# A change to a kernel

A Trainium2 kernel in raw Bass. Each change is traced through the code before it is run; then its result is given, and at the end why.

## The inputs

The reference program's inputs, by name, type and shape:

~~~text
x: float32 [16, 256, 256]
ctx_1024: float32 [16, 77, 256]
L0_xattn_Wq: float32 [256, 256]
L0_xattn_bq: float32 [256]
L0_xattn_Wkv: float32 [256, 512]
L0_xattn_bkv: float32 [512]
L0_xattn_Wp: float32 [256, 256]
L0_xattn_bp: float32 [256]
L0_ffn_ln_g: float32 [256]
L0_ffn_ln_b: float32 [256]
L0_ffn_router_w: float32 [256, 8]
L0_ffn_eg: float32 [8, 256]
L0_ffn_eb: float32 [8, 256]
L0_ffn_W1: float32 [8, 256, 1024]
L0_ffn_b1: float32 [8, 1024]
L0_ffn_W2: float32 [8, 256, 1024]
L0_ffn_b2: float32 [8, 1024]
L0_ffn_Wo: float32 [8, 1024, 256]
L0_ffn_bo: float32 [8, 256]
~~~

## The kernel

This version passes the check below. Parts that the changes do not touch are left out, as marked.

~~~python
from contextlib import ExitStack
import numpy as np
import concourse.bass as bass
from concourse import mybir
from concourse.alu_op_type import AluOpType as ALU
F32 = mybir.dt.float32
F32R = mybir.dt.float32r
BF16 = mybir.dt.bfloat16
I32 = mybir.dt.int32
U32 = mybir.dt.uint32
ACTF = mybir.ActivationFunctionType
AXX = mybir.AxisListType.X
P = 128
BATCH, SEQ, D = 16, 256, 256
CTX = 77
HEADS, HD = 16, 16
# ... lines 17 to 20 left out
TOKENS = BATCH * SEQ
NT = TOKENS // P
PAIRS = NT // 2
DC = D // P
HC = HIDDEN // P
HPC = HEADS // DC
HPB = HPC // 2
HALF = HPB * HD
# ... lines 29 to 96 left out
    after = j + 2 if kinds[0:2] == "HQ" else j + 1
# ... lines 98 to 151 left out
PR, ZR = 4, 5
MV = 4
SCALE = 1.0 / float(np.sqrt(HD))
FIRST_ROUND, OVERLAP = -5, NT
LAST_ROUND = NT + 8
LATE_GATES = PAIRS - 3
SCORES_OF_BATCH = 8
KEY_PIECES = 3 * HPC
def misc_turns():
    order = []
    for i in range(FIRST_ROUND, LAST_ROUND + 1):
        even, nb = i % 2 == 0, i // 2 + 1
        batch = 0 <= nb < BATCH
        uses = [("attn", i - 2)] if 0 <= i - 2 < NT else []
        uses += [("k", nb // 2)] if batch and even and nb % 2 == 0 else []
        uses += [("v", nb)] if batch and even else []
        uses += [("q", nb)] if batch and not even else []
        uses += [("logits", i - 5)] if 0 <= i - 5 < NT else []
        uses += [("proj", i - 2)] if 0 <= i - 2 < NT else []
        uses += [("place", i // 2 - 4)] if even and 0 <= i // 2 - 4 < PAIRS else []
        uses += [("xn", i + 3)] if 0 <= i + 3 < NT else []
        uses += [("xf", i - 4)] if 0 <= i - 4 < NT else []
        uses += [("rows", 0), ("rows", 1)] if i == NT - 2 else []
        order += [(i, u) for u in uses]
    turns, last, side = {}, [None, None], 0
    for i, u in order:
        side = 1 if i >= OVERLAP + LAG else 1 - side
        turns[u] = (side, last[side])
        last[side] = u
    return turns, last
def build(nc, a, out):
    with ExitStack() as ctx:
        scope = [ctx]
        def sb(name, shape, dt=F32):
            return scope[-1].enter_context(nc.sbuf_tensor(name, shape, dt))
        def sem(name):
            return ctx.enter_context(nc.semaphore(name))
        def sems(name, n):
            return [sem(f"{name}{i}") for i in range(n)]
        z_rows = nc.dram_tensor("z_rows", [EXPERTS * CAP, ZW], F32, kind="Internal").ap()
        v_flat = nc.dram_tensor("v_flat", [BATCH, KEYS, VW], F32, kind="Internal").ap()
        f_const, f_bv, f_rows, f_wk, f_wv, f_wq, f_wp, f_router = (
            sem(n) for n in ("f_const", "f_bv", "f_rows", "f_wk", "f_wv", "f_wq", "f_wp",
                             "f_router"))
        f_x, f_ctx = sems("f_x", XR), sems("f_ctx", 2)
        f_kblocks, f_vstore, f_vload = (sems(n, 2) for n in ("f_kblocks", "f_vstore", "f_vload"))
        f_x1, f_put = sems("f_x1_", 3), sems("f_put", ZR)
        f_dump, f_pad, f_scatter = sem("f_dump"), sem("f_pad"), sem("f_scatter")
        f_raw, f_whole = sems("f_raw", 3), sems("f_whole", 2)
        f_par, f_zg = sems("f_par", PR), sems("f_zg", 2)
        (bq_ready, setup_ready, half_ready, zeros_ready, ones_ready, mv_ready, blocks_ready) = (
            sem(n) for n in ("bq_ready", "setup_ready", "half_ready", "zeros_ready",
                             "ones_ready", "mv_ready", "blocks_ready"))
        (x_summed, x_var, xn_made, xb_made, x1_made, x1_summed, x1_var, y_made,
         xf_part, xf_made, xf_summed, xf_var, z_made, rstd_step, rstd_made) = (
# ... lines 207 to 215 stand in the diff
            sem(n) for n in ("k_out", "k_high", "xn_t_out", "q_out", "q_high",
                             "exp_made", "probs_t_out", "attn_t_out", "xf_t_out", "logits_out"))
        (k_mm, v_mm, xn_t_mm, q_mm, scores_mm, probs_t_mm, values_mm, attn_t_mm, proj_mm,
         xf_t_mm, logits_mm, place_mm) = (
            sem(n) for n in ("k_mm", "v_mm", "xn_t_mm", "q_mm", "scores_mm",
                             "probs_t_mm", "values_mm", "attn_t_mm", "proj_mm", "xf_t_mm",
                             "logits_mm", "place_mm"))
        (picked, chosen_made, both_made, cum_made, gap_made, gap_exp, gate_sum_made, g1_made,
         g2_made, marked, place_read, slot_made, totals_out, table_step, early_known, pads_known,
         full_known, half_known, quarter_known) = (
            sem(n) for n in ("picked", "chosen_made", "both_made", "cum_made", "gap_made",
                             "gap_exp", "gate_sum_made", "g1_made", "g2_made", "marked",
                             "place_read", "slot_made", "totals_out", "table_step",
                             "early_known", "pads_known", "full_known", "half_known",
                             "quarter_known"))
        (w_high, w_low, rows_t_mm, rows_scaled, rows_high, rows_low, gate_mm, up_mm, down_mm,
         gate_out, gate_clipped, silu_made, hid_made, hid_clipped, hid_high, hid_low, y_added,
         y_clipped, y_scaled, last_mm, last_added, last_clipped, first_found, part_gates, gate_known, token_kept) = (
            sem(n) for n in ("w_high", "w_low", "rows_t_mm", "rows_scaled", "rows_high",
                             "rows_low", "gate_mm", "up_mm", "down_mm", "gate_out",
                             "gate_clipped", "silu_made", "hid_made", "hid_clipped", "hid_high",
                             "hid_low", "y_added", "y_clipped", "y_scaled", "last_mm", "last_added", "last_clipped",
                             "first_found",
                             "part_gates", "gate_known", "token_kept"))
        banks = [ctx.enter_context(nc.psum_tensor(f"bank{i}", [P, 512], F32)) for i in range(8)]
        const = sb("const", [P, C_END])
        ident = const[:, C_IDENT:C_IDENT + P]
        iota = const[:, C_IOTA:C_IOTA + P]
        half = sb("half", [P, 3])
        no_sums = sb("no_sums", [1, EXPERTS])
        silu_loaded = sb("silu_loaded", [P, 1])
        count1 = sb("count1", [1, EXPERTS])
        count2 = sb("count2", [1, EXPERTS])
        over = sb("over", [1, EXPERTS, 16])
        (n_full1, end1, start1, taken1, halves, rest, pairs, end2, start2, taken2, left, end3,
         start3, row0, quarters, odd, end4, start4, taken4, last_row) = (
             sb(n, [1, EXPERTS]) for n in (
             "n_full1", "end1", "start1", "taken1", "halves", "rest", "pairs", "end2", "start2",
             "taken2", "left", "end3", "start3", "row0", "quarters", "odd", "end4", "start4",
             "taken4", "last_row"))
        begun = sb("begun", [1, MAX_HALF, EXPERTS])
        ended = sb("ended", [1, MAX_HALF, EXPERTS])
        row_in = sb("row_in", [1, MAX_HALF, EXPERTS])
        expert_f = sb("expert_f", [1, MAX_HALF])
        tables = {}
        for name, n in (("early", N_EARLY), ("full", N_LATE), ("half", MAX_HALF),
                        ("quarter", N_QUARTER)):
            tables[name] = (sb(f"{name}_expert", [1, n], I32), sb(f"{name}_row", [1, n], I32))
        tile_count = sb("tile_count", [1, 1], I32)
        pad_at = sb("pad_at", [1, EXPERTS], I32)
        par = [sb(f"par{i}", [P, X_END]) for i in range(PR)]
        bo_row = [sb(f"bo_row{i}", [P, D]) for i in range(PR)]
        is_first = sb("is_first", [P, 2, 4])
        gate = [sb(f"gate{i}", [P, 4]) for i in range(4)]
        token = [sb(f"token{i}", [P, 4], I32) for i in range(4)]
# ... lines 271 to 287 left out
        xn_t = [sb(f"xn_t{i}", [P, DC, SEQ]) for i in range(2)]
        q_t = sb("q_t", [P, DC, SEQ])
# ... lines 290 to 292 left out
        k_lo = [part[0][:, 2, :, :].rearrange("p c n -> p (c n)")[
            :, 0:DC * 2 * HPB * CTX].rearrange("p (m g h k) -> p m g h k", m=DC, g=2, h=HPB)
                for part in (wh, wl)]
        q_parts = [sb(f"q_parts{i}", [P, DC, 2, SEQ], F32R) for i in range(2)]
# ... lines 297 to 315 left out
        z = [sb(f"z{i}", [P, 2, ZW]) for i in range(ZR)]
# ... lines 317 to 332 left out
        both = sb("both", [P, NT, EXPERTS], BF16)
# ... lines 334 to 352 left out
        misc_read = {"attn": lambda i: (attn_t_out, i + 1),
                     "q": lambda b: (q_out, 2 * b + 2), "proj": lambda i: (x1_made, i + 1),
                     "xn": lambda i: (xn_t_out, i + 1), "logits": lambda i: (logits_out, i + 1),
                     "k": lambda b: (k_out, 2 * b + 2), "v": lambda b: (v_added, b + 1),
# ... lines 357 to 376 left out
        def puts(s, upto):
            return 64 * ((upto - s + ZR - 1) // ZR)
# ... lines 379 to 392 left out
        def sync_program(e):
# ... lines 394 to 403 left out
            def spread_keys(b):
                e.wait_ge(k_low, b // 2 + 1)
# ... lines 406 to 409 left out
                for h in range(HPC):
                    g, j = divmod(h, HPB)
                    part = slice(h * HD, (h + 1) * HD)
                    other = slice((1 - g) * HALF + j * HD, (1 - g) * HALF + (j + 1) * HD)
                    for rows_of, dst, w in ((part, k_hi, 0), (other, k_hi, 0), (part, k_lo, 1)):
                        e.dma_start(dst[b % 2][rows_of, :, g, j, :].bitcast(F32),
                                    k_parts[part, w, :, b % 2, :].bitcast(F32)).then_inc(
                                        f_kblocks[b % 2], 16)
            def store_values(b):
                e.wait_ge(v_added, b + 1)
                e.dma_start(v_flat[b].rearrange("(h k) d -> k h d", h=HEADS),
                            v_sb[b % 2][:, :, :]).then_inc(f_vstore[b % 2], 16)
            def load_values(b):
                e.wait_ge(f_vstore[b % 2], 16 * (b // 2 + 1))
                if b >= 2:
                    e.wait_ge(v_spread, 6 * (b - 1))
# ... lines 426 to 517 left out
            def wait_puts(upto):
                for s, fl in enumerate(f_put):
                    e.wait_ge(fl, puts(s, upto))
# ... lines 521 to 589 left out
                    e.wait_ge(fl, 16 * N_QUARTER)
                for s, fl in enumerate(f_par):
                    e.wait_ge(fl, 32 * ((tiles - s + PR - 1) // PR))
                for s, fl in enumerate(f_zg):
                    e.wait_ge(fl, 16 * ((tiles - s + 1) // 2))
                e.wait_ge(f_scatter, 16 * SUB0[tiles])
            for j in range(2, 4):
                tile(j)
            e.wait_ge(half_known, 1)
            count = e.value_load(tile_count[0:1, 0:1], min_val=MIN_TILES, max_val=MAX_TILES)
            tiles_from(e, 4, count, tile, ending)
        def pool_program(e):
            steps, kept = [0], [0]
            def stepped(instruction):
                steps[0] += 1
                instruction.then_inc(rstd_step, 1)
                e.wait_ge(rstd_step, steps[0])
            def make_xf(i):
                e.wait_ge(y_made, i + 1)
                if i == 0:
                    e.wait_ge(f_rows, 32)
                if i >= XFR:
                    e.wait_ge(xf_t_mm, i - XFR + 1)
                    e.wait_ge(z_made, i - XFR + 1)
                e.tensor_tensor(xf[i % XFR][:, :], y[i % 2][:, :], g_row, ALU.mult).then_inc(
                    xf_part, 1)
                e.wait_ge(xf_part, i + 1)
                e.tensor_tensor(xf[i % XFR][:, :], xf[i % XFR][:, :], b_row, ALU.add).then_inc(
                    xf_made, 1)
            def roots(r):
                q = r % MV
                if 0 <= r + 5 < NT:
                    e.wait_ge(x_var, r + 6)
                if 0 <= r - 2 < NT:
                    e.wait_ge(x1_var, r - 1)
                if 0 <= r - 4 < NT:
                    e.wait_ge(xf_var, r - 3)
                stepped(e.tensor_tensor(root[:, :], mv[:, q, :, 1], const[:, C_ADD:C_ADD + 3],
                                        ALU.add))
                stepped(e.tensor_tensor(root[:, :], root[:, :], half[:, :], ALU.pow))
                late = r - MV
                if 0 <= late + 5 < NT:
                    e.wait_ge(xn_made, late + 6)
                if 0 <= late - 2 < NT:
                    e.wait_ge(y_made, late - 1)
                if 0 <= late - 4 < NT:
                    e.wait_ge(z_made, late - 3)
                stepped(e.tensor_tensor(
                    scale[:, q, :, :], root[:, :].unsqueeze(1).broadcast_to([P, 2, 3]),
                    const[:, C_SIGN:C_SIGN + 6].rearrange("p (s k) -> p s k", s=2), ALU.mult))
                e.tensor_tensor(shift[:, q, :], mv[:, q, :, 0], scale[:, q, 1, :],
                                ALU.mult).then_inc(rstd_made, 1)
            def add_bp(i):
                if i == 0:
                    e.wait_ge(f_wp, 32)
# ... lines 645 to 650 stand in the diff
                    e.wait_ge(values_mm, 2 * b - 2)
                vm = const[:, C_VMASK:C_VMASK + KB * BLOCK_HEADS].rearrange(
                    "p (i j) -> p i j", i=KB)
                for j in range(BLOCK_HEADS):
                    for parts, lo, hi in ((P, 0, KB - 1), (TAIL, KB - 1, KB)):
                        e.tensor_tensor(
                            v_blocks[b % 2][0:parts, lo:hi, j, :], v_rep[b % 2][0:parts, lo:hi, :],
                            vm[0:parts, lo:hi, j:j + 1].broadcast_to([parts, hi - lo, VW]),
                            ALU.mult).then_inc(v_spread, 1)
            def put_rows(p):
                e.wait_ge(slot_made, p + 1)
                e.wait_ge(g2_made, min(p, LATE_GATES) + 1)
                e.wait_ge(marked, 2 * p + 2)
                e.wait_ge(z_made, 2 * p + 2)
                for t in range(2):
                    for k in range(2):
                        e.indirect_dma_start(
                            out=z_rows, out_offset=bass.IndirectOffsetOnAxis(
                                ap=slot[:, 2 * p + t, k:k + 1], axis=0),
                            in_=z[p % ZR][:, t, :], in_offset=None,
                            bounds_check=EXPERTS * CAP - 1, oob_is_err=True).then_inc(
                                f_put[p % ZR], 16)
            for i in range(2):
                for blocks in (k_hi, k_lo):
                    e.memset(blocks[i][:, :, :, :, :].bitcast(F32), 0.0).then_inc(blocks_ready, 1)
            e.memset(half[:, :], -0.5).then_inc(half_ready, 1)
            e.memset(zeros[:, :], 0.0).then_inc(zeros_ready, 1)
            for i in range(2):
                e.memset(v_sb[i][:, :, HD:VW], 1.0).then_inc(ones_ready, 1)
            e.memset(mv[:, :, :, :], 1.0).then_inc(mv_ready, 1)
            e.wait_ge(half_ready, 1)
            e.wait_ge(mv_ready, 1)
            e.wait_ge(f_const, 32)
            def keep(j):
                n, info = SUBS[j], zg[j % 2]
                e.wait_ge(f_zg[j % 2], 16 * (j // 2 + 1))
                e.wait_ge(f_par[j % PR], 32 * (j // PR + 1))
                if j >= 4:
                    e.wait_ge(f_scatter, 16 * SUB0[j - 3])
                    e.wait_ge(y_scaled, SUB0[j - 3])
                e.tensor_copy(token[j % 4][:, 0:n], info[:, 0:n, Z_TOKEN].bitcast(I32)).then_inc(
                    token_kept, 1)
                if j:
                    e.wait_ge(gate_known, j)
                e.tensor_scalar(is_first[:, 0, 0:n], info[:, 0:n, Z_FIRST],
                                par[j % PR][:, X_E:X_E + 1], None, ALU.is_equal).then_inc(
                                    first_found, 1)
                e.tensor_scalar(is_first[:, 1, 0:n], info[:, 0:n, Z_FIRST],
                                par[j % PR][:, X_E:X_E + 1], 1.0, ALU.is_equal,
                                ALU.subtract).then_inc(first_found, 1)
                e.wait_ge(first_found, 2 * j + 2)
                for k, col in enumerate((Z_G1, Z_G2)):
                    e.tensor_tensor(is_first[:, k, 0:n], is_first[:, k, 0:n], info[:, 0:n, col],
                                    ALU.mult).then_inc(part_gates, 1)
                e.wait_ge(part_gates, 2 * j + 2)
                e.tensor_tensor(gate[j % 4][:, 0:n], is_first[:, 0, 0:n], is_first[:, 1, 0:n],
                                ALU.subtract).then_inc(gate_known, 1)
            def scatter(j):
                if j == 0:
                    e.wait_ge(f_dump, 16 * (ROW_HALF // P))
                    for s, fl in enumerate(f_x1):
                        e.wait_ge(fl, 16 * ((NT - s + 2) // 3))
                e.wait_ge(token_kept, j + 1)
                for s in range(SUBS[j]):
                    e.wait_ge(y_scaled, SUB0[j] + s + 1)
                    if j and s == 0:
                        e.wait_ge(f_scatter, 16 * SUB0[j])
                    e.indirect_dma_start(
                        out=out, out_offset=bass.IndirectOffsetOnAxis(
                            ap=token[j % 4][:, s:s + 1], axis=0),
                        in_=yo[j % 2][:, s, :], in_offset=None, bounds_check=ROWS - 1,
                        oob_is_err=True, compute_op=ALU.add).then_inc(f_scatter, 16)
            for i in range(FIRST_ROUND, LAST_ROUND + 1):
                if 0 <= i - 3 < NT:
                    make_xf(i - 3)
                if i % 2 and 0 <= i // 2 + 1 < BATCH:
                    spread_values(i // 2 + 1)
                if i <= NT + 3:
# ... lines 729 to 734 stand in the diff
                if i == NT + 4:
                    put_rows(LATE_GATES - 2)
                    put_rows(LATE_GATES - 1)
                    keep(0)
            for p in range(LATE_GATES, PAIRS):
                put_rows(p)
            def tile(j, more=True):
                if more:
                    keep(j + 1)
                if j:
                    scatter(j - 1)
            def ending(tiles):
                scatter(tiles - 1)
            for j in range(2):
                tile(j)
            e.wait_ge(half_known, 1)
            count = e.value_load(tile_count[0:1, 0:1], min_val=MIN_TILES, max_val=MAX_TILES)
            tiles_from(e, 2, count, tile, ending)
        def act_program(e):
            def keys(t):
                ps = misc_of("k", t)
                e.wait_ge(k_mm, t + 1)
                if t:
                    e.wait_ge(k_low, t)
                    for fl in f_kblocks:
                        e.wait_ge(fl, 16 * KEY_PIECES * t)
                else:
                    e.wait_ge(f_const, 32)
                for m in range(DC):
                    e.activation(k_t[:, m, :, :].rearrange("p s k -> p (s k)"),
                                 ps[:, 2 * m * CTX:2 * (m + 1) * CTX], ACTF.Identity,
                                 bias=qk_bias[:, DC + m:DC + m + 1]).then_inc(k_out, 1)
                e.wait_ge(k_out, 2 * t + 2)
                e.activation(k_parts[:, 0, :, :, :], k_t[:, :, :, :], ACTF.Copy).then_inc(k_high, 1)
            def xn_t_copy(i):
                b, s = divmod(i, 2)
                e.wait_ge(xn_t_mm, i + 1)
                if b >= 2:
                    e.wait_ge(q_mm, b - 1)
                e.activation(xn_t[b % 2][:, :, s * P:(s + 1) * P],
                             misc_of("xn", i)[:, 0:DC * P].rearrange("p (c k) -> p c k", c=DC),
                             ACTF.Copy).then_inc(xn_t_out, 1)
            def queries(b):
                ps = misc_of("q", b)
# ... lines 779 to 784 stand in the diff
                    e.activation(q_t[:, m, :], ps[:, m * SEQ:(m + 1) * SEQ], ACTF.Identity,
                                 bias=bq_scaled[:, m:m + 1], scale=SCALE).then_inc(q_out, 1)
                e.wait_ge(q_out, 2 * b + 2)
                if b >= 2:
                    e.wait_ge(scores_mm, SCORES_OF_BATCH * (b - 1))
                for g in range(2):
                    part = slice(g * HALF, (g + 1) * HALF)
                    e.activation(q_parts[b % 2][part, :, g, :], q_t[part, :, :],
                                 ACTF.Copy).then_inc(q_high, 1)
            def exp_scores(i, m):
                e.wait_ge(less_max, 4 * i + 2 * m + 2)
                part = probs[i % 2][:, m * HPC:(m + 1) * HPC, :]
                e.activation(part, part, ACTF.Exp).then_inc(exp_made, 1)
            def probs_t_copy(i, g):
                ps = trans_bank[(3 * i + g) % 2]
                e.wait_ge(probs_t_mm, 3 * i + g + 1)
                if i >= 2 and g == 0:
                    e.wait_ge(values_mm, i - 1)
                k0 = 4 * g
                if g < 2:
                    e.activation(probs_t[i % 2][:, k0:k0 + 4, :],
                                 ps[:, :].rearrange("p (j k) -> p j k", k=P),
                                 ACTF.Copy).then_inc(probs_t_out, 1)
                else:
                    e.activation(probs_t[i % 2][:, k0, :], ps[:, 0:P], ACTF.Copy)
                    e.activation(probs_t[i % 2][0:TAIL, k0 + 1, :], ps[0:TAIL, P:2 * P],
                                 ACTF.Copy).then_inc(probs_t_out, 1)
            def attn_t_copy(i):
                e.wait_ge(attn_t_mm, i + 1)
                if i >= 2:
                    e.wait_ge(proj_mm, i - 1)
                e.activation(attn_t[i % 2][:, :, :],
                             misc_of("attn", i)[:, 0:DC * P].rearrange("p (c k) -> p c k", c=DC),
                             ACTF.Copy).then_inc(attn_t_out, 1)
            def xf_t_copy(i):
                e.wait_ge(xf_t_mm, i + 1)
                if i >= 2:
                    e.wait_ge(logits_mm, i - 1)
                e.activation(xf_t[i % 2][:, :, :],
                             misc_of("xf", i)[:, 0:DC * P].rearrange("p (c k) -> p c k", c=DC),
                             ACTF.Copy).then_inc(xf_t_out, 1)
            def logits_copy(i):
                e.wait_ge(logits_mm, i + 1)
                if i >= 2:
                    e.wait_ge(best_index, i - 1)
                e.activation(logits[i % 2][:, :], misc_of("logits", i)[:, 0:EXPERTS],
                             ACTF.Copy).then_inc(logits_out, 1)
            def make_xn(i):
                r, q = rstd_of(0, i)
                e.wait_ge(rstd_made, r + 6)
                if i >= 2:
                    e.wait_ge(xn_t_mm, i - 1)
                e.activation(xn[i % 2][:, :], xs[i % XR][:, :], ACTF.Identity,
                             bias=shift[:, q, 0:1], scale=scale[:, q, 0, 0:1]).then_inc(xn_made, 1)
            def make_y(i):
# ... lines 840 to 845 left out
            def make_z(i):
# ... lines 847 to 849 left out
                if p >= ZR and t == 0:
                    e.wait_ge(f_put[p % ZR], puts(p % ZR, p - ZR + 1))
                e.activation(z[p % ZR][:, t, 0:D], xf[i % XFR][:, :], ACTF.Identity,
                             bias=shift[:, q, 2:3], scale=scale[:, q, 0, 2:3]).then_inc(z_made, 1)
            def mark(p):
                e.wait_ge(picked, p + 1)
                if p >= ZR:
                    e.wait_ge(f_put[p % ZR], puts(p % ZR, p - ZR + 1))
                e.activation(z[p % ZR][:, :, Z_TOKEN].bitcast(I32),
                             const[:, C_TOKEN + 2 * p:C_TOKEN + 2 * p + 2], ACTF.Copy).then_inc(
                                 marked, 1)
                e.activation(z[p % ZR][:, :, Z_FIRST], pick[p % 2][:, :, 0], ACTF.Copy).then_inc(
                    marked, 1)
            def gate_exp(p0, p1):
                e.wait_ge(gap_made, p1)
                part = gates[:, 2 * p0:2 * p1]
                e.activation(part, part, ACTF.Exp).then_inc(gap_exp, 1)
# ... lines 867 to 982 left out
            def drain_rest(i):
# ... lines 984 to 989 left out
                if i % 2 == 0 and p < PAIRS:
                    if p < LATE_GATES:
                        gate_exp(p, p + 1)
                    if p == PAIRS - 1:
                        gate_exp(LATE_GATES, PAIRS)
                    if p in (LATE_GATES - 1, PAIRS - 1):
# ... lines 996 to 1048 left out
            for j in range(2):
                tile(j)
            e.wait_ge(half_known, 1)
            count = e.value_load(tile_count[0:1, 0:1], min_val=MIN_TILES, max_val=MAX_TILES)
            tiles_from(e, 2, count, tile, ending)
        def dve_program(e):
            steps = [0]
            def stepped(instruction):
                steps[0] += 1
                instruction.then_inc(table_step, 1)
                e.wait_ge(table_step, steps[0])
            def softmax_input(i, m):
                if m == 0 and i >= 2:
                    e.wait_ge(probs_t_mm, 3 * (i - 1))
                u0 = 4 * i + 2 * m
                for g in range(2):
                    u = u0 + g
                    hs = slice(m * HPC + g * HPB, m * HPC + (g + 1) * HPB)
                    view = score_bank[u % 3][:, 0:HPB * CTX].rearrange("p (h k) -> p h k", h=HPB)
                    e.wait_ge(scores_mm, u + 1)
                    e.tensor_reduce(maxes[i % 2][:, hs], view, AXX, ALU.max).then_inc(max_found, 1)
                for g in range(2):
                    u = u0 + g
                    hs = slice(m * HPC + g * HPB, m * HPC + (g + 1) * HPB)
                    view = score_bank[u % 3][:, 0:HPB * CTX].rearrange("p (h k) -> p h k", h=HPB)
                    e.wait_ge(max_found, u + 1)
                    e.tensor_tensor(probs[i % 2][:, hs, :], view,
                                    maxes[i % 2][:, hs].unsqueeze(2).broadcast_to([P, HPB, CTX]),
                                    ALU.subtract).then_inc(less_max, 1)
            def low_keys(t):
                e.wait_ge(k_high, t + 1)
                e.tensor_tensor(k_parts[:, 1, :, :, :], k_t[:, :, :, :],
                                k_parts[:, 0, :, :, :].bitcast(F32), ALU.subtract).then_inc(
                                    k_low, 1)
            def mv_free(r):
                if r - MV >= FIRST_ROUND:
                    e.wait_ge(rstd_made, r - MV + 6)
            def xf_sums(i):
                e.wait_ge(xf_made, i + 1)
                e.bn_stats(stats[:, 2, i % MV, :], xf[i % XFR][:, :]).then_inc(xf_summed, 1)
            def xf_variance(i):
                r, q = rstd_of(2, i)
                e.wait_ge(xf_summed, i + 1)
                mv_free(r)
                e.bn_aggr(mv[:, q, 2, :], stats[:, 2, i % MV, :]).then_inc(xf_var, 1)
            def make_x1(i):
                e.wait_ge(proj_mm, i + 1)
                e.wait_ge(xb_made, i + 1)
                if i >= 3:
                    e.wait_ge(f_x1[i % 3], 16 * (i // 3))
                    e.wait_ge(y_made, i - 2)
                e.tensor_tensor(x1[i % 3][:, :], misc_of("proj", i)[:, 0:D], xs[i % XR][:, :],
                                ALU.add).then_inc(x1_made, 1)
            def low_queries(b):
                for g in range(2):
# ... lines 1104 to 1111 stand in the diff
                e.bn_stats(stats[:, 1, i % MV, :], x1[i % 3][:, :]).then_inc(x1_summed, 1)
            def x1_variance(i):
                r, q = rstd_of(1, i)
                e.wait_ge(x1_summed, i + 1)
                mv_free(r)
                e.bn_aggr(mv[:, q, 1, :], stats[:, 1, i % MV, :]).then_inc(x1_var, 1)
            def x_sums(i):
                e.wait_ge(f_x[i % XR], 16 * (i // XR + 1))
                e.bn_stats(stats[:, 0, i % MV, :], xs[i % XR][:, :]).then_inc(x_summed, 1)
            def x_variance(i):
                r, q = rstd_of(0, i)
                e.wait_ge(x_summed, i + 1)
                mv_free(r)
                e.bn_aggr(mv[:, q, 0, :], stats[:, 0, i % MV, :]).then_inc(x_var, 1)
            def normalized(i):
                view = value_bank[:, 0:HEADS * VW].rearrange("p (h d) -> p h d", h=HEADS)
                e.wait_ge(values_mm, i + 1)
                e.reciprocal(recip[i % 2][:, :].unsqueeze(2), view[:, :, HD:VW]).then_inc(
                    recip_made, 1)
                e.wait_ge(recip_made, i + 1)
                if i >= 2:
                    e.wait_ge(attn_t_mm, i - 1)
                e.tensor_tensor(attn[i % 2][:, :].rearrange("p (h d) -> p h d", h=HEADS),
                                view[:, :, 0:HD],
                                recip[i % 2][:, :].unsqueeze(2).broadcast_to([P, HEADS, HD]),
                                ALU.mult).then_inc(attn_made, 1)
            def best_experts(i):
                p, t = divmod(i, 2)
                e.wait_ge(logits_out, i + 1)
                e.max(best[:, i, :], logits[i % 2][:, :]).then_inc(best_made, 1)
                e.wait_ge(best_made, i + 1)
                if t == 0 and p >= 2:
                    e.wait_ge(picked, p - 1)
                e.max_index(best_idx[p % 2][:, t, :], best[:, i, :], logits[i % 2][:, :]).then_inc(
                    best_index, 1)
            def add_value_bias(b):
                e.wait_ge(v_mm, b + 1)
                if b == 0:
                    e.wait_ge(f_bv, 16)
                    e.wait_ge(ones_ready, 2)
                if b >= 2:
                    e.wait_ge(f_vstore[b % 2], 16 * (b // 2))
                e.tensor_tensor(v_sb[b % 2][:, :, 0:HD],
                                misc_of("v", b)[0:CTX, 0:D].rearrange("k (h d) -> k h d", h=HEADS),
                                bv_row[0:CTX, :].rearrange("k (h d) -> k h d", h=HEADS),
                                ALU.add).then_inc(v_added, 1)
            def route(p):
                t0 = slice(2 * p, 2 * p + 2)
                if p >= 2:
                    e.wait_ge(marked, 2 * p - 2)
                e.wait_ge(best_index, 2 * p + 2)
                e.tensor_copy(pick[p % 2][:, :, :], best_idx[p % 2][:, :, 0:2]).then_inc(picked, 1)
                e.tensor_tensor(gates[:, t0], best[:, t0, 1], best[:, t0, 0],
                                ALU.subtract).then_inc(gap_made, 1)
                e.wait_ge(picked, p + 1)
# ... lines 1167 to 1198 left out
            def gate_norm(p0, p1):
                e.wait_ge(gap_exp, min(p0, LATE_GATES) + 1)
                for p in range(p0, p1):
                    if p >= ZR:
                        e.wait_ge(f_put[p % ZR], puts(p % ZR, p - ZR + 1))
                e.tensor_scalar(gate_sum[:, 2 * p0:2 * p1], gates[:, 2 * p0:2 * p1], 1.0, None,
                                ALU.add).then_inc(gate_sum_made, 1)
                e.wait_ge(gate_sum_made, min(p0, LATE_GATES) + 1)
                for p in range(p0, p1):
                    e.reciprocal(z[p % ZR][:, :, Z_G1], gate_sum[:, 2 * p:2 * p + 2]).then_inc(
                        g1_made, 1)
                for p in range(p0, p1):
                    e.wait_ge(g1_made, p + 1)
                    mul = e.tensor_tensor(z[p % ZR][:, :, Z_G2], gates[:, 2 * p:2 * p + 2],
                                          z[p % ZR][:, :, Z_G1], ALU.mult)
                mul.then_inc(g2_made, 1)
            def span(dst_n, dst_end, dst_start):
                stepped(e.tensor_tensor_scan(dst_end[:, :], dst_n[:, :], no_sums[:, :], 0.0, ALU.add,
                                             ALU.add))
                stepped(e.tensor_tensor(dst_start[:, :], dst_end[:, :], dst_n[:, :], ALU.subtract))
# ... lines 1219 to 1224 left out
            def spread_slots(n, end, start):
# ... lines 1226 to 1231 left out
                stepped(e.tensor_tensor(begun[:, 0:n, :], begun[:, 0:n, :], ended[:, 0:n, :],
                                        ALU.subtract))
# ... lines 1234 to 1264 left out
            def count_halves():
# ... lines 1266 to 1269 left out
                stepped(e.scalar_tensor_tensor(odd[:, :], halves[:, :], float(ROW_HALF),
                                               count2[:, :], ALU.mult, ALU.subtract))
                stepped(e.tensor_scalar(odd[:, :], odd[:, :], float(P), None, ALU.is_ge))
                stepped(e.scalar_tensor_tensor(quarters[:, :], halves[:, :], 2.0, odd[:, :],
                                               ALU.mult, ALU.subtract))
# ... lines 1275 to 1277 left out
                stepped(e.tensor_tensor(halves[:, :], halves[:, :], taken4[:, :], ALU.subtract))
# ... lines 1279 to 1282 left out
            def full_table():
                spread_slots(N_LATE, end2, start2)
                taken_by(taken2, N_LATE)
                stepped(e.tensor_tensor(row0[:, :], taken1[:, :], start2[:, :], ALU.subtract))
# ... lines 1287 to 1289 left out
            def half_table():
# ... lines 1291 to 1297 left out
                stepped(e.scalar_tensor_tensor(row0[:, :], taken2[:, :], 2.0, start3[:, :], ALU.mult,
                                               ALU.subtract))
# ... lines 1300 to 1322 left out
            def round_ops(i):
# ... lines 1324 to 1334 left out
                if not even and 0 <= p < PAIRS:
                    if p < LATE_GATES:
                        gate_norm(p, p + 1)
                    elif p == PAIRS - 1:
                        gate_norm(LATE_GATES, PAIRS)
# ... lines 1340 to 1376 left out
            def low_weights(j, w, c, more=True):
# ... lines 1378 to 1381 left out
                e.tensor_tensor(wl[q][:, w, c, :], raw[w][:, c, :], wh[q][:, w, c, :].bitcast(F32),
                                ALU.subtract).then_inc(w_low, 1)
            def low_rows(j):
# ... lines 1385 to 1388 left out
                e.tensor_tensor(xl[j % 2][:, :, 0:n], xa[:, :, 0:n],
                                xh[j % 2][:, :, 0:n].bitcast(F32), ALU.subtract).then_inc(
# ... lines 1391 to 1417 left out
            def low_hidden(n):
# ... lines 1419 to 1421 left out
                e.tensor_tensor(hl[n % (HR - 1)][:, :], hid[n % 3][:, :],
                                hh[n % HR][:, :].bitcast(F32), ALU.subtract).then_inc(hid_low, 1)
            def finish_tile(j):
                n = SUBS[j]
                e.wait_ge(down_mm, UNIT0[j + 1])
                if j == 1:
                    for s, fl in enumerate(f_put):
                        e.wait_ge(fl, puts(s, PAIRS))
# ... lines 1430 to 1453 left out
                at_low = rows_at(j)[3]
                for u in range(UNITS[j]):
                    n = UNIT0[j] + u
                    if more and u == at_low:
                        low_rows(j + 1)
                    if u:
                        for piece in splits(j, u - 1, more):
                            low_weights(*piece, more)
                    elif j:
                        for piece in splits(j - 1, UNITS[j - 1] - 1):
                            low_weights(*piece)
                    late(n, UNIT0[j + 1])
                    if not more and u == CLOSE_AT:
                        finish_tile(j - 1)
                        clip_out(j - 1)
                    clip_gate(n)
                    if more and u == LAG - 1 and j:
                        finish_tile(j - 1)
                    if outputs_after(j, u) is not None:
                        clip_out(outputs_after(j, u))
                    if j == 0:
                        round_ops(OVERLAP + u)
                        if u == UNITS[0] - 1:
                            count_halves()
                    if j == 1 and u == 0:
                        full_table()
                    if j == 1 and u == 2:
                        half_table()
                    if j == 2 and u == 2:
                        quarter_table()
            def ending(tiles):
                j = tiles - 1
                late(UNIT0[tiles], UNIT0[tiles])
                late(UNIT0[tiles] + 1, UNIT0[tiles])
                e.wait_ge(f_scatter, 16 * SUB0[j - 1])
                for s in range(SUBS[j]):
                    rows = yo[j % 2][:, s, :]
                    e.wait_ge(last_mm, s + 1)
                    e.tensor_tensor(rows, last_bank(j, s)[:, 0:D], bo_row[j % PR][:, :],
                                    ALU.add).then_inc(last_added, 1)
                    e.wait_ge(last_added, s + 1)
                    e.tensor_scalar(rows, rows, CLIP_OUT, -CLIP_OUT, ALU.min, ALU.max).then_inc(
                        last_clipped, 1)
            for j in range(2):
                tile(j)
            count = e.value_load(tile_count[0:1, 0:1], min_val=MIN_TILES, max_val=MAX_TILES)
            tiles_from(e, 2, count, tile, ending)
        def pe_program(e):
            def claim(name, i):
                bank, before = misc[name, i]
                if before:
                    e.wait_ge(*misc_read[before[0]](before[1]))
                return misc_bank[bank]
            def scores(i, m):
                b, s = divmod(i, 2)
# ... lines 1509 to 1514 stand in the diff
                        e.wait_ge(less_max, u0 + g - 2)
                    for k, ks in enumerate((k_hi, k_lo)):
                        mm = e.matmul(score_bank[(u0 + g) % 3][:, 0:HPB * CTX],
                                      q_parts[b % 2][:, m, g, s * P:(s + 1) * P],
                                      ks[b % 2][:, m, g, :, :].rearrange("p h k -> p (h k)"),
                                      start=(k == 0), stop=(k == 1))
                    mm.then_inc(scores_mm, 1)
            def transpose_probs(i, g):
                v = 3 * i + g
                ps = trans_bank[v % 2]
                flat = probs[i % 2][:, :, :].rearrange("p h k -> p (h k)")
                if g == 0:
                    e.wait_ge(exp_made, 2 * i + 2)
                if v >= 2:
                    e.wait_ge(probs_t_out, v - 1)
                for j, k in enumerate(range(4 * g, min(4 * g + 4, KB))):
                    size = P if k < KB - 1 else TAIL
                    mm = e.transpose(ps[0:size, j * P:(j + 1) * P], flat[:, k * P:k * P + size],
                                     ident)
                mm.then_inc(probs_t_mm, 1)
            def transpose_attn(i):
                ps = claim("attn", i)
                e.wait_ge(attn_made, i + 1)
                for c in range(DC):
                    mm = e.transpose(ps[:, c * P:(c + 1) * P], attn[i % 2][:, c * P:(c + 1) * P],
                                     ident)
                mm.then_inc(attn_t_mm, 1)
            def queries(b):
                ps = claim("q", b)
                e.wait_ge(xn_t_out, 2 * b + 2)
                if b == 0:
                    e.wait_ge(f_wq, 16)
                for m in range(DC):
                    for c in range(DC):
                        mm = e.matmul(ps[:, m * SEQ:(m + 1) * SEQ], wq[:, c, m * P:(m + 1) * P],
                                      xn_t[b % 2][:, c, :], start=(c == 0), stop=(c == DC - 1))
                mm.then_inc(q_mm, 1)
            def project(i):
                ps = claim("proj", i)
                e.wait_ge(attn_t_out, i + 1)
                if i == 0:
                    e.wait_ge(f_wp, 32)
                for c in range(DC):
                    mm = e.matmul(ps[:, 0:D], attn_t[i % 2][:, c, :], wp[:, c, :], start=(c == 0),
                                  stop=(c == DC - 1))
                mm.then_inc(proj_mm, 1)
            def transpose_xn(i):
                ps = claim("xn", i)
                e.wait_ge(xn_made, i + 1)
                for c in range(DC):
                    mm = e.transpose(ps[:, c * P:(c + 1) * P], xn[i % 2][:, c * P:(c + 1) * P],
                                     ident)
                mm.then_inc(xn_t_mm, 1)
            def twice(at, moving):
                size, n = moving.shape
# ... lines 1570 to 1574 left out
            def values(i):
                b = i // 2
                if i:
                    e.wait_ge(attn_made, i)
                if i % 2 == 0:
                    e.wait_ge(v_spread, 6 * (b + 1))
# ... lines 1581 to 1671 left out
            def round_second(i):
                if NT - 2 <= i < NT:
                    e.wait_ge(less_max, 4 * i)
# ... lines 1675 to 1692 left out
            def transpose_rows(j, cols):
                e.wait_ge(f_zg[j % 2], 16 * (j // 2 + 1))
                for c in cols:
                    if j == 0:
                        claim("rows", c)
                    elif j == 1:
                        e.wait_ge(less_max, 4 * NT)
# ... lines 1700 to 1710 left out
            def up(n, w, ps, free, done):
                j, u = UNIT_OF[n]
                cols = WIDTH if TYPES[j] == "F" else ROW_HALF
                if n == 0:
                    e.wait_ge(less_max, 4 * NT)
# ... lines 1716 to 1747 left out
            def down(n, more=True):
                j, u = UNIT_OF[n]
                q = split_before(j) % 2
                if u == 0:
                    if j:
                        e.wait_ge(y_added, YBANK0[j])
                    else:
                        e.wait_ge(attn_made, NT)
# ... lines 1756 to 1810 left out
            e.wait_ge(less_max, 4 * NT - 2)
# ... lines 1812 to 1852 left out
def kernel(**inputs):
# ... lines 1854 to 1898 left out
    return r.results[0]["out_rows"][0:TOKENS].reshape(BATCH, SEQ, D)
~~~

## The check

Each version is built for the chip and then run in the instruction-level simulator with its race detector on. The run must end, and the outputs must be finite and agree with the reference within bounds. A version can fail by a data race, a semaphore race, a deadlock, NaN or inf, wrong values, a read of memory that it has not written, or a refusal by the build. The simulator fills memory that was never written with NaN and refuses most reads of bytes that still belong to an earlier tile. The race detector takes semaphore waits and drains, with what follows from them, as order. Queue order serves between TensorE's matmuls and transposes, except in the row-tile case below; on another engine it does not order a compute instruction's write after an earlier compute instruction's read, whatever the distance. It also counts as data races, when nothing orders them, two engines on one PSUM bank and 32-partition quadrant, reads included; two matmuls from different row tiles of one tiling mode into one bank and quadrant; and two Pool instructions in which different Q7 cores both read or both write the same 16 partitions, the cores being counted from each operand's start partition. A wait on an engine's compute instruction covers its earlier compute instructions. Most reads of SBUF or PSUM bytes last written under another tensor's name are refused, padding included.

## Change 1, to the kernel above

~~~diff
--- before.py
+++ after.py
@@ -207,9 +207,9 @@
             sem(n) for n in ("x_summed", "x_var", "xn_made", "xb_made", "x1_made",
                              "x1_summed", "x1_var", "y_made", "xf_part", "xf_made",
                              "xf_summed", "xf_var", "z_made", "rstd_step", "rstd_made"))
-        (k_low, q_low, v_added, v_spread, max_found, less_max, recip_made, attn_made, best_made,
+        (k_low, q_low, q_late, v_added, v_spread, max_found, less_max, recip_made, attn_made, best_made,
          best_index) = (
-            sem(n) for n in ("k_low", "q_low", "v_added", "v_spread", "max_found", "less_max",
+            sem(n) for n in ("k_low", "q_low", "q_late", "v_added", "v_spread", "max_found", "less_max",
                              "recip_made", "attn_made", "best_made", "best_index"))
         (k_out, k_high, xn_t_out, q_out, q_high, exp_made, probs_t_out, attn_t_out,
          xf_t_out, logits_out) = (
@@ -645,6 +645,19 @@
                 e.wait_ge(xn_made, i + 1)
                 e.tensor_tensor(xs[i % XR][:, :], xs[i % XR][:, :], bp_row, ALU.add).then_inc(
                     xb_made, 1)
+            def late_queries(b):
+                e.wait_ge(xb_made, 2 * b + 1)
+                put = min(b - 5, LATE_GATES - 2)
+                if put > 0:
+                    e.wait_ge(f_put[(put - 1) % ZR], puts((put - 1) % ZR, put))
+                for g in range(2):
+                    part = slice(g * HALF, (g + 1) * HALF)
+                    other = slice((1 - g) * HALF, (2 - g) * HALF)
+                    e.wait_ge(q_high, 2 * b + g + 1)
+                    e.tensor_tensor(q_parts[b % 2][other, :, g, P:SEQ], q_t[part, :, P:SEQ],
+                                    q_parts[b % 2][part, :, g, P:SEQ].bitcast(F32),
+                                    ALU.subtract).then_inc(q_late, 1)
+                    e.wait_ge(q_late, 2 * b + g + 1)
             def spread_values(b):
                 e.wait_ge(f_vload[b % 2], 32 * (b // 2 + 1))
                 if b >= 2:
@@ -729,6 +742,8 @@
                     roots(i)
                 if 0 <= i < NT:
                     add_bp(i)
+                if 0 <= i < NT and i % 2 == 0:
+                    late_queries(i // 2)
                 p = i // 2 - 5
                 if i % 2 == 0 and 0 <= p < LATE_GATES - 2:
                     put_rows(p)
@@ -779,6 +794,7 @@
                 e.wait_ge(q_mm, b + 1)
                 if b:
                     e.wait_ge(q_low, 2 * b)
+                    e.wait_ge(q_late, 2 * b)
                 else:
                     e.wait_ge(bq_ready, 1)
                 for m in range(DC):
@@ -1104,8 +1120,8 @@
                     part = slice(g * HALF, (g + 1) * HALF)
                     other = slice((1 - g) * HALF, (2 - g) * HALF)
                     e.wait_ge(q_high, 2 * b + g + 1)
-                    e.tensor_tensor(q_parts[b % 2][other, :, g, :], q_t[part, :, :],
-                                    q_parts[b % 2][part, :, g, :].bitcast(F32),
+                    e.tensor_tensor(q_parts[b % 2][other, :, g, 0:P], q_t[part, :, 0:P],
+                                    q_parts[b % 2][part, :, g, 0:P].bitcast(F32),
                                     ALU.subtract).then_inc(q_low, 1)
             def x1_sums(i):
                 e.wait_ge(x1_made, i + 1)
@@ -1509,6 +1525,8 @@
                 if s == 0 and m == 0:
                     e.wait_ge(q_low, 2 * b + 2)
                     e.wait_ge(f_kblocks[b % 2], 16 * KEY_PIECES * (b // 2 + 1))
+                if s == 1 and m == 0:
+                    e.wait_ge(q_late, 2 * b + 2)
                 u0 = 4 * i + 2 * m
                 for g in range(2):
                     if u0 + g >= 3:
~~~

### Trace

1. The hunks in order.
- Hunk 1 adds the semaphore `q_late`.
- Hunk 2 adds `late_queries(b)` on Pool. It waits on `xb_made`, `f_put`, `q_high` and `q_late`, reads `q_t` and `q_parts[b % 2]`, and writes `q_parts[b % 2][other, :, g, P:SEQ]`.
- Hunk 3 calls it in even rounds `i`, with `b = i // 2`, after `add_bp(i)` and before `put_rows(p)`.
- Hunk 4 makes ACT `queries(b)` wait for `q_late >= 2 * b`.
- Hunk 5 narrows DVE `low_queries` to columns `0:P`.
- Hunk 6 makes PE `scores` wait for `q_late >= 2 * b + 2` at `s == 1 and m == 0`.

2. Constants. `NT = 32`, `PAIRS = 16`, `DC = 2`, `HPC = 8`, `HPB = 4`, `HALF = 64`, `LATE_GATES = 13`, `ZR = 5`. For `g = 0`, `part` is 0:64 and `other` is 64:128; for `g = 1` they swap. Each new instruction covers 64 partitions × 2 × 128 elements.

3. Counts of `q_late`. Rounds 0, 2, ..., 30 give `b = 0..15`, with two increments each, so the value is `2b + 2` after batch `b` and 32 at the end. PE waits for 2, 18 and 32 at `b = 0, 8, 15`; ACT waits for 2 at `b = 1` and 30 at `b = 15`. Pool is the only producer, and each increment is awaited by `e.wait_ge(q_late, 2 * b + g + 1)` before the next is issued. Each value therefore belongs to one instruction.

4. Are the operands written before they are read? ACT writes all of `q_t[:, m, :]`, then `q_parts[b % 2][part, :, g, :]` with `then_inc(q_high, 1)`. Pool waits `q_high >= 2 * b + g + 1`, which covers both writes. The output is the other partition half of slot `g`; DVE fills columns 0:128 and Pool 128:256. PE reads `s * P:(s + 1) * P`, so `s = 0` needs only `q_low` and `s = 1` needs `q_late`, which it now awaits. All four (half, `g`) blocks are written under the name `q_parts` in both column ranges.

5. Overwrites. ACT rewrites `q_t` for batch `b` after `q_late >= 2b`, which covers both Pool reads of batch `b - 1` and the older read of `q_parts[b % 2]` from `b - 2`. Pool's write over what PE read for `b - 2` follows from `q_high`, because ACT raised it after `e.wait_ge(scores_mm, SCORES_OF_BATCH * (b - 1))`. ACT's `g = 1` copy writes partitions 64:128 of slot 1 while Pool's `g = 0` writes partitions 64:128 of slot 0, which are different bytes. DVE and Pool use disjoint columns. These orders hold.

6. Legality. All three operands are in SBUF, as GpSimd requires. The two inputs share their partitions, and the output starts 64 partitions away. The output dtype is F32R, and the printed Pool instructions that write F32R tiles do so through `.bitcast(F32)`. Whether a Pool `tensor_tensor` may write F32R, or write to a shifted partition range, the Trainium skill does not say. This point stays open as a build risk.

7. The Q7 core rule, earlier neighbours. Cores count from each operand's start partition. For `g = 0`, core 0 writes partitions 64 to 79, which core 4 writes in a 128-partition instruction. For `g = 1`, core 0 reads partitions 64 to 79. Each new instruction must therefore be ordered against every other Pool instruction with which different Q7 cores both read or both write the same 16 partitions, since the Trainium skill, GPSIMD Engine Reference, states that consecutive Pool instructions are no barrier between cores. `e.wait_ge(xb_made, 2 * b + 1)` equals `i + 1`, the increment of `add_bp(i)` issued just before. That wait covers `make_xf`, `roots` and earlier compute instructions.

8. Later neighbours. `g = 0` is awaited before `g = 1` starts, and `g = 1` is awaited before `put_rows(p)` or the next round's `make_xf`. The later side of each compute pair is closed by `e.wait_ge(q_late, 2 * b + g + 1)`.

9. Pool's indirect DMAs in flight. Rounds issue `put_rows(p)` with `p = b - 5` for `0 <= p < 11`, after `late_queries(b)`. Before `late_queries(b)` the issued puts are `p = 0..b - 6`, numbering `min(b - 5, 11)`, which is `put`.
- `b = 6`: `put = 1`, `f_put[0] >= 64 * ((1 - 0 + 4) // 5) = 64`, the four DMAs of `p = 0`.
- `b = 11`: `put = 6`, `f_put[0] >= 64 * (10 // 5) = 128`, for `p = 0` and `p = 5`.
- `b = 15`: `put = 10`, `f_put[4] >= 64 * (10 // 5) = 128`, for `p = 4` and `p = 9`.
Each wait names the full count of the latest put, already issued, and earlier puts were awaited at earlier `b`. The next use of that semaphore is five puts later, so no other increment can meet the value.

10. Deadlock through PE. Does Pool's round `2b` depend on something that waits for `late_queries(b)`? `misc_turns` places `("q", nb)` in odd round `i = 2b - 1`, since `(2b - 1) // 2 + 1 = b`; for `b = 0` this is round −1. It places `("attn", i - 2)` two rounds after the tile number, so tile `2b + 1` has its attention transpose in round `2b + 3`. Pool's round `2b` needs `y_made >= 2b - 2`, `x1_var >= 2b - 1` (tile `2b - 2`, projected in round `2b`), `xn_made >= 2b + 1` in `add_bp` and `2b + 2` in `roots`, and `q_high`. The round bodies of PE, ACT and DVE are left out, so the round of `scores(2b + 1, 0)` is not printed.

11. Bounding it from printed lines. For `NT - 2 <= i < NT`, `round_second(i)` waits `less_max >= 4 * i`, the scores of tile `i - 1`, which suggests `scores(2b + 1)` in round `2b + 1` or `2b + 2`. In both cases `project(2b - 2)` of round `2b` comes earlier on PE, and Pool's needs are met. A cycle would need `scores(2b + 1, 0)` ahead of `project(2b - 2)` in round `2b`, which no printed line shows.

12. Deadlock through ACT. `queries(b + 1)` in round `2b + 1` waits for Pool's round `2b`. Pool's needs from ACT there are `make_y(2b - 3)`, `make_xn(2b + 1)` and `make_z(2b - 7)`. `("xn", i + 3)` transposes tile `2b + 1` in round `2b - 2`, so that tile is made earlier. `roots` for tile `2b - 3`'s second norm ran in round `2b - 1`, and Pool already consumes `y` of that tile in round `2b`, before ACT's round `2b + 1` by round number. No cycle follows from these numbers.

13. Values. The subtraction is the same high/low split on columns 128:256, on the fp32 elementwise path.

14. Weighing. No race, count error or unwritten read was found. The riskiest new access is the partition-shifted Pool write and read beside other Pool work. It is closed by `e.wait_ge(xb_made, 2 * b + 1)` before it, the `f_put` wait for the puts, and `e.wait_ge(q_late, 2 * b + g + 1)` after it. The open risks are a build refusal of the F32R or shifted output on Pool, then a cycle in the unprinted round order. The forecast is a pass.

Verdict before the run: it passes the check (chance of passing: 66 in 100).

### Result

The version passed the check. It also gave the right result on a Trainium2 chip.

## Why change 1 passed

A near version failed with a data race:

~~~text
RaceCondition: Serialization hazard (Pool instruction with Q7 core 4 reading SBUF partitions 64-79 then Pool instruction with Q7 core 0 reading SBUF partitions 64-79): the earlier instruction completes at semaphore $129 >= 64 and engine Pool has only waited for $129 >= 0 when the current instruction issues; two Q7 cores both reading, or both writing, the same 16 SBUF partitions at the same time can corrupt data and hang the Pool engine (seen on trn2 hardware). Make the Pool engine wait for the earlier instruction's completion before it issues the current one.
Earlier instruction:
[cut]
~~~

From that version to this one:

~~~diff
--- before.py
+++ after.py
@@ -648,4 +648,7 @@
             def late_queries(b):
                 e.wait_ge(xb_made, 2 * b + 1)
+                put = min(b - 5, LATE_GATES - 2)
+                if put > 0:
+                    e.wait_ge(f_put[(put - 1) % ZR], puts((put - 1) % ZR, put))
                 for g in range(2):
                     part = slice(g * HALF, (g + 1) * HALF)
~~~

The weakest place is the `g = 1` subtraction in `late_queries`. Its inputs `q_t[part, :, P:SEQ]` and `q_parts[b % 2][part, :, g, P:SEQ]` start at partition 64, so Q7 core 0 reads partitions 64-79. The indirect DMAs of `put_rows`, issued two rounds earlier, take `slot` from partition 0, where core 4 serves 64-79. The wait on `xb_made` does not cover a DMA's completion. `e.wait_ge(f_put[(put - 1) % ZR], puts((put - 1) % ZR, put))` does.

The near version lacks that wait. Its message names core 4, then core 0, both reading 64-79, with completion at 64 and only 0 awaited. The likely pair is a DMA of `put_rows(0)` (4 × 16 = 64 on `f_put[0]`) and `late_queries(6)`, where `put = 1` and `puts(0, 1) = 64`. In the original kernel the printed Pool operands of these rounds start at partition 0, so the same core met the same partitions.

The near version on a chip: not run.

The trace in hindsight. No step that the verdict rests on is found false. Step 12's list of what Pool needs from ACT is incomplete: it leaves out `q_high`, which ACT's `queries(b)` raises and step 10 names. Steps 7 and 9 decided it: 7 saw core 0 reading partitions 64 to 79 at `g = 1`, and 9 tied the `f_put` wait to the puts in flight. The values 64, 128 and 128 at `b = 6, 11, 15` recount. Steps 10 to 12 rested on left-out round bodies, step 11 on a guessed round for `scores`, step 6 on the unprinted dtype of `k_hi` and `k_lo`. The result settles the open doubts: the F32R, partition-shifted Pool output built and gave the right result on a chip, and no cycle arose.

To carry over. When a change adds a Pool instruction whose operands start at a partition other than 0, list every Pool instruction that can still be in flight, indirect DMAs issued from Pool included. Check that each DMA is awaited on its own completion semaphore at the full count, or that an explicit Pool drain stands between, because a wait on a later Pool compute instruction does not cover it.
